# A change to a kernel

A Trainium2 kernel in Tile for eight cores. Each change is traced through the code before it is run; then its result is given, and at the end why.

## The inputs

From the reference program:

~~~python
kernel_name = 'mk_seq_postln_d1_jaxref_r8_13f5da'
~~~

The reference program's inputs, by name, type and shape, before any split over the cores:

~~~text
L0_attn_hidden_states: bfloat16 [2, 512, 512]
L0_attn_w_in: bfloat16 [1284, 512]
L0_attn_conv_w: bfloat16 [768, 4]
L0_attn_conv_b: bfloat16 [768]
L0_attn_A_log: bfloat16 [4]
L0_attn_D: bfloat16 [4]
L0_attn_dt_bias: bfloat16 [4]
L0_attn_w_out: bfloat16 [512, 512]
L0_attn_ln1_w: bfloat16 [512]
L0_attn_ln2_w: bfloat16 [512]
L0_attn_gate_w: bfloat16 [1792, 512]
L0_attn_up_w: bfloat16 [1792, 512]
L0_attn_down_w: bfloat16 [512, 1792]
L0_ffn_w_gate: bfloat16 [8, 170, 64]
L0_ffn_w_up: bfloat16 [8, 170, 64]
L0_ffn_w_down: bfloat16 [8, 64, 170]
~~~

## The kernel

This version passes the check below. Parts that the changes do not touch are left out, as marked.

~~~python
from contextlib import ExitStack
import numpy as np
import concourse.bass as bass
import concourse.tile as tile
from concourse import mybir
from concourse.libnrt import ArmIdentity
from concourse.replica_groups import get_dma_mask_from_physical
F32 = mybir.dt.float32
BF16 = mybir.dt.bfloat16
ALU = mybir.AluOpType
ACT = mybir.ActivationFunctionType
EPS = 1e-5
_TRIPLES = [(1, 2, 3), (1, 4, 5), (1, 7, 6), (2, 4, 6), (2, 5, 7), (3, 4, 7), (3, 6, 5)]
def _oct_signs():
    s = np.zeros((8, 8, 8))
    s[0, 0, 0] = 1.0
    for i in range(1, 8):
        s[0, i, i] = 1.0
        s[i, 0, i] = 1.0
        s[i, i, 0] = -1.0
    for a, b, c in _TRIPLES:
        for x, y, z in ((a, b, c), (b, c, a), (c, a, b)):
            s[x, y, z] = 1.0
            s[y, x, z] = -1.0
    return [[int(s[i ^ k, i, k]) for k in range(8)] for i in range(8)]
SIGN = _oct_signs()
ARRIVALS = (2, 4, 6, 1, 3, 5, 7)
SG = ((1, 1), (1, -1), (-1, 1), (-1, -1))
def input_shard_spec():
    return {}
def kernel(tc, ins, outs):
    nc = tc.nc
    P = "L0_attn_"
    ins = {k: v[tuple(slice(None) for _ in v.shape)] for k, v in ins.items()}
    out_d = outs[0][:, :, :].flatten_outer_dims()
    x_d = ins[P + "hidden_states"].flatten_outer_dims()
    w_in = ins[P + "w_in"]
    HV = (slice(0, 256), slice(256, 512))
# ... lines 39 to 45 left out
    ):
        def ps(name, dt=F32):
            return pp.tile([128, 512 if dt == F32 else 1024], dt, name=name, tag="b")
        def mm(out, lhsT, rhs, start, stop, **kw):
            nc.tensor.matmul(out, lhsT=lhsT, rhs=rhs, start=start, stop=stop, **kw)
        def ts(out, in0, s1, op0=ALU.mult, s2=None, op1=None, eng=None):
            kw = {} if op1 is None else {"op1": op1}
            (eng or nc.vector).tensor_scalar(out=out, in0=in0, scalar1=s1, scalar2=s2, op0=op0, **kw)
        def tt(out, in0, in1, op, eng=None):
            (eng or nc.vector).tensor_tensor(out=out, in0=in0, in1=in1, op=op)
        def rsqrt(out, a, b):
            tt(out, a, b, ALU.add, eng=nc.gpsimd)
            tt(out, out, nhalf[:], ALU.pow, eng=nc.gpsimd)
        def stt(out, in0, scalar, in1, op0, op1, **kw):
            nc.vector.scalar_tensor_tensor(out=out, in0=in0, scalar=scalar, in1=in1, op0=op0, op1=op1, **kw)
        def act(out, in_, func, **kw):
            nc.scalar.activation(out=out, in_=in_, func=func, **kw)
        ctx.enter_context(tc.manual_schedule(engines={
            mybir.EngineType.PE, mybir.EngineType.Activation, mybir.EngineType.DVE, mybir.EngineType.Pool,
            mybir.EngineType.SP}))
        LNEXP = "natural_log_exp_and_others"
        nc.scalar.preload_act_table_set(LNEXP)
        psp = nc.sync.partition_id()
        pa = nc.scalar.partition_id()
        xs = [ap.tile([128, 512], BF16, name=f"x{s}") for s in range(4)]
        for s, eng, pid in ((3, nc.sync, psp), (1, nc.scalar, pa), (2, nc.sync, psp), (0, nc.scalar, pa)):
            chunk = (pid + (s + 5)) % 8
            eng.dma_start(out=xs[s][:], in_=x_d[bass.ds(chunk * 128, 128), :])
        ones = wp.tile([128, 128], BF16, name="ones")
        nc.vector.memset(ones[:], 1.0)
        par = {n: wp.tile([128, w], BF16, name="par" + n) for n, w in (("c", 512), ("1", 128), ("d", 512), ("2", 128))}
        for t in par.values():
            nc.vector.memset(t[:], 0.0)
        heat = wp.tile([128, 512], BF16, name="heat")
        nc.vector.memset(heat[:], 0.0)
        def warm(n, cols=512):
            heatp = ps("heatp")
            for _ in range(n):
                mm(heatp[:, 0:cols], ones[:], heat[:, 0:cols], True, True)
        ident = wp.tile([128, 128], BF16, name="ident")
        nc.gpsimd.affine_select(out=ident[:], in_=ones[:], pattern=[[-1, 128]], compare_op=ALU.is_equal,
                                fill=0.0, base=0, channel_multiplier=1)
        cw = wp.tile([128, 6, 4], BF16, name="cw")
        cb = wp.tile([128, 768], BF16, name="cb")
        half1 = wp.tile([128, 128], BF16, name="half1")
        hp = wp.tile([128, 3, 4], BF16, name="hp")
        nc.vector.memset(half1[:], 0.5)
        nc.vector.memset(cb[:], 0.0)
        later = wp.tile([128, 128], BF16, name="later")
        tri = wp.tile([128, 128], BF16, name="tri")
        nc.gpsimd.affine_select(out=later[:], in_=ones[:], pattern=[[-1, 128]], compare_op=ALU.is_gt,
                                fill=0.0, base=0, channel_multiplier=1)
        nc.gpsimd.affine_select(out=tri[:], in_=ones[:], pattern=[[1, 128]], compare_op=ALU.is_ge,
                                fill=0.0, base=0, channel_multiplier=-1)
        nc.gpsimd.dma_start(out=par["c"][0:6, :], in_=ins[P + "conv_w"].rearrange("(g p) j -> g (p j)", p=128))
        nc.gpsimd.dma_start(out=par["1"][0:4, :], in_=ins[P + "ln1_w"].rearrange("(k p) -> k p", p=128))
        nc.gpsimd.dma_start(out=par["d"][0:4, :], in_=w_in[1280:1284, :])
        nc.gpsimd.dma_start(out=hp[:, 0, :], in_=ins[P + "dt_bias"].unsqueeze(0).to_broadcast([128, 4]))
        nc.gpsimd.dma_start(out=hp[:, 1, :], in_=ins[P + "A_log"].unsqueeze(0).to_broadcast([128, 4]))
        nc.gpsimd.dma_start(out=cb[0:1, :], in_=ins[P + "conv_b"].unsqueeze(0))
        diag = wp.tile([128, 24, 128], BF16, name="diag")
        cwf = cw[:].rearrange("p g j -> p (g j)")
        def diags(lo, hi):
            nc.gpsimd.affine_select(
                out=diag[:, lo:hi, :], in_=cwf[:, lo:hi].unsqueeze(2).to_broadcast([128, hi - lo, 128]),
                pattern=[[0, hi - lo], [-1, 128]], compare_op=ALU.is_equal, fill=0.0, base=0, channel_multiplier=1)
        wbx = wp.tile([128, 4, 256], BF16, name="wbx")
        wdt = wp.tile([128, 4, 4], BF16, name="wdt")
        wc = wp.tile([128, 4, 512], BF16, name="wc")
        wz = wp.tile([128, 4, 512], BF16, name="wz")
        wo = wp.tile([128, 4, 512], BF16, name="wo")
        nc.sync.dma_start_transpose(out=wbx[:], in_=w_in[512:768, :])
        nc.sync.dma_start_transpose(out=wc[:], in_=w_in[768:1280, :])
        nc.sync.dma_start_transpose(out=wz[:], in_=w_in[0:512, :])
        nc.sync.dma_start_transpose(out=wo[:], in_=ins[P + "w_out"][:, :])
        GR = [(0, 4), (4, 3), (7, 4), (11, 3)]
        wg = [wp.tile([128, 4, 896], BF16, name=f"wg{i}") for i in range(2)]
        wu = [wp.tile([128, 4, 896], BF16, name=f"wu{i}") for i in range(2)]
        wd = [wp.tile([128, 7, 512], BF16, name=f"wd{i}") for i in range(2)]
        for i in range(2):
            nc.sync.dma_start_transpose(out=wg[i][:], in_=ins[P + "gate_w"][i * 896:(i + 1) * 896, :])
            nc.sync.dma_start_transpose(out=wu[i][:], in_=ins[P + "up_w"][i * 896:(i + 1) * 896, :])
        for i in range(2):
            nc.sync.dma_start_transpose(out=wd[i][:], in_=ins[P + "down_w"][:, i * 896:(i + 1) * 896])
        og = wp.tile([85, 8, 128], BF16, name="og")
        ou = wp.tile([85, 8, 128], BF16, name="ou")
        oh = [wp.tile([85, 2, 512], BF16, name=f"oh{c}") for c in range(2)]
        def split_rows(c):
            nc.gpsimd.tensor_copy(out=oh[c][:].rearrange("p h (j d) -> p j h d", d=64),
                                  in_=(og, ou)[c][:].rearrange("p j (h d) -> p j h d", h=2))
        od = wp.tile([128, 4, 170], BF16, name="od")
        def load_up(t, n, lo, eng):
            eng.dma_start(out=t[:, lo:lo + 4, :], in_=ins[n].rearrange("j (p h) d -> p j (h d)", h=2)[:, lo:lo + 4, :])
        def load_down(lo, eng):
            eng.dma_start(out=od[:, lo:lo + 2, :],
                                in_=ins["L0_ffn_w_down"].rearrange("(a j) o d -> (j o) a d", j=2)[:, lo:lo + 2, :])
        pv = nc.vector.partition_id()
        steps = wp.tile([128, 7], F32, name="steps")
        nc.vector.memset(steps[:, 0:3], 0.0)
        nc.vector.memset(steps[:, 3:7], 1.0)
        mask = wp.tile([128, 4], F32, name="mask")
        nc.vector.tensor_copy(out=mask[:], in_=steps[:, bass.ds(pv % 4, 4)])
        eps1 = wp.tile([128, 1], F32, name="eps1")
        nc.vector.memset(eps1[:], EPS)
        every = ap.tile([128, 8, 512], BF16, name="every")
        sums = ap.tile([128, 3], F32, name="sums")
        nc.vector.memset(sums[:], 0.0)
        onesf = wp.tile([128, 128], F32, name="onesf")
        nc.vector.memset(onesf[:], 1.0)
        sgn = wp.tile([128, 2], F32, name="sgn")
# ... lines 156 to 159 left out
        xpre = ap.tile([128, 515], BF16, name="xpre")
        bpre = ap.tile([128, 515], BF16, name="bpre")
        cpre = ap.tile([128, 4, 131], BF16, name="cpre")
        nc.vector.memset(xpre[:, 0:3], 0.0)
        nc.vector.memset(bpre[:, 0:3], 0.0)
        Am = ap.tile([128, 8, 128], BF16, name="Am")
        Ar = ap.tile([128, 4, 128], BF16, name="Ar")
        odp = wp.tile([128, 4, 256], BF16, name="odp")
        nc.vector.memset(Ar[:], 0.0)
        nc.vector.memset(odp[:], 0.0)
        ss = ap.tile([128, 4], F32, name="ss")
        r1 = ap.tile([128, 4], F32, name="r1")
        junk = ap.tile([128, 512], F32, name="junk")
        junkv = ap.tile([128, 512], BF16, name="junkv")
        dg = wp.tile([128, 4, 128], BF16, name="dg")
        xtp = [ps("xt_ps") for k in range(5)]
        warm(8)
        def square(s, eng):
            if eng is nc.scalar:
                act(junk[:], xs[s][:], ACT.Square, accum_out=ss[:, s:s + 1])
            else:
                stt(junkv[:], xs[s][:], 1.0, xs[s][:], ALU.mult, ALU.mult, accum_out=ss[:, s:s + 1])
        ln1f = wp.tile([128, 4], F32, name="ln1f")
        xT = ap.tile([128, 4, 512], BF16, name="xT")
        def rscale(lo, hi):
            act(r1[:, lo:hi], ss[:, lo:hi], ACT.Ln, scale=1.0 / 512, bias=eps1[:])
            act(r1[:, lo:hi], r1[:, lo:hi], ACT.Exp, scale=-0.5)
        def diag_r(s):
            ts(dg[:, s, :], ident[:], r1[:, s:s + 1], ALU.mult, mask[:, s:s + 1], ALU.mult)
        def scaled_t(s):
            for k in range(4):
                mm(xtp[4 if s == 0 and k > 1 else s][:, k * 128:(k + 1) * 128], xs[s][:, k * 128:(k + 1) * 128], dg[:, s, :], True, True)
        def evac(s, eng, ks=(0, 1, 2, 3)):
            o = slice(s * 128, s * 128 + 128)
            if eng is nc.vector:
                n = len(ks)
                tt(xT[:, ks[0]:ks[0] + n, o], xtp[s][:, ks[0] * 128:(ks[0] + n) * 128].rearrange("p (k t) -> p k t", t=128),
                   ln1f[:, ks[0]:ks[0] + n].unsqueeze(2).to_broadcast([128, n, 128]), ALU.mult)
            else:
                for k in ks:
                    act(xT[:, k, o], xtp[s or 4][:, k * 128:(k + 1) * 128], ACT.Copy, scale=ln1f[:, k:k + 1])
        square(3, nc.scalar)
        square(1, nc.vector)
        rscale(3, 4)
        square(2, nc.scalar)
        diag_r(3)
        scaled_t(3)
        wdp = ps("wdp")
        for k in range(4):
            mm(wdp[:, k * 4:k * 4 + 4], par["d"][:, k * 128:(k + 1) * 128], ident[:, 0:4], True, True)
        mm(wdp[:, 16:20], par["1"][:], ident[:, 0:4], True, True)
        cr = par["c"][:].rearrange("g (p j) -> g j p", j=4)
        for j in range(4):
            mm(wdp[:, 24 + j * 6:30 + j * 6], cr[:, j, :], ident[:, 0:6], True, True)
        warm(3)
        square(0, nc.vector)
        rscale(1, 3)
        nc.scalar.copy(out=ln1f[:], in_=wdp[:, 16:20])
        nc.scalar.mul(out=cw[:].rearrange("p g j -> p j g"), in_=wdp[:, 24:48].rearrange("p (j g) -> p j g", j=4), mul=0.5)
        nc.scalar.copy(out=wdt[:].rearrange("p k h -> p (k h)"), in_=wdp[:, 0:16])
        nc.gpsimd.dma_start(out=hp[:, 2, :], in_=ins[P + "D"].unsqueeze(0).to_broadcast([128, 4]))
        nc.gpsimd.dma_start(out=par["2"][0:4, :], in_=ins[P + "ln2_w"].rearrange("(k p) -> k p", p=128))
        load_up(og, "L0_ffn_w_gate", 0, nc.gpsimd)
        diags(0, 8)
        diags(8, 24)
        load_up(ou, "L0_ffn_w_up", 0, nc.gpsimd)
        rscale(0, 1)
        for s in (2, 1, 0):
            diag_r(s)
            scaled_t(s)
        evac(3, nc.scalar)
        evac(2, nc.vector)
        evac(1, nc.vector)
        evac(0, nc.vector, (0, 1))
        evac(0, nc.scalar, (2, 3))
        load_up(og, "L0_ffn_w_gate", 4, nc.scalar)
        negA = wp.tile([128, 4], F32, name="negA")
        act(negA[:], hp[:, 1, :], ACT.Exp)
        dtp = ps("dtp")
        xp, bp = ps("xp"), ps("bp")
        for s in (3, 2, 1, 0):
            rows = slice(s * 128, (s + 1) * 128)
            for k in range(4):
                mm(dtp[:, s * 4:s * 4 + 4], xT[:, k, rows], wdt[:, k, :], k == 0, k == 3)
            for g, t in ((0, xp), (1, bp)):
                for k in range(4):
                    mm(t[:, rows], wbx[:, k, g * 128:(g + 1) * 128], xT[:, k, rows], k == 0, k == 3)
        v = ap.tile([128, 4, 4], F32, name="v")
        nv = ap.tile([128, 4, 4], F32, name="nv")
        dt = ap.tile([128, 4, 4], F32, name="dt")
        dtm = ap.tile([128, 4, 4], F32, name="dtm")
        a = ap.tile([128, 4, 4], F32, name="a")
        nA = wp.tile([128, 4, 4], F32, name="nA")
        ab = ap.tile([128, 16], BF16, name="ab")
        alo = ap.tile([128, 16], BF16, name="alo")
        af = a[:].rearrange("p s h -> p (s h)")
        stt(nA[:], mask[:].unsqueeze(2).to_broadcast([128, 4, 4]), -1.0, negA[:].unsqueeze(1).to_broadcast([128, 4, 4]),
            ALU.mult, ALU.mult)
        tt(v[:], dtp[:, 0:16].rearrange("p (s h) -> p s h", s=4), hp[:, 0, :].unsqueeze(1).to_broadcast([128, 4, 4]), ALU.add)
        stt(nv[:], v[:], -1.0, v[:], ALU.mult, ALU.min)
        act(nv[:], nv[:], ACT.Exp)
        act(nv[:], nv[:], ACT.Ln, bias=1.0)
        nc.scalar.preload_act_table_set("exp_and_others")
        stt(dt[:], v[:], 0.0, nv[:], ALU.max, ALU.add)
        tt(a[:], dt[:], nA[:], ALU.mult)
        aU = [ap.tile([128, 4, 128], BF16, name=f"aU{i}") for i in range(2)]
        nc.vector.tensor_copy(out=ab[:], in_=af)
        tt(alo[:], af, ab[:], ALU.subtract)
        for i, t in enumerate((ab, alo)):
            nc.gpsimd.affine_select(
                out=aU[i][:], in_=t[:, 12:16].unsqueeze(2).to_broadcast([128, 4, 128]),
                pattern=[[0, 4], [1, 128]], compare_op=ALU.is_ge, fill=0.0, base=0, channel_multiplier=-1)
        dI = wp.tile([128, 4, 128], BF16, name="dI")
        nc.gpsimd.affine_select(
            out=dI[:], in_=hp[:, 2, :].unsqueeze(2).to_broadcast([128, 4, 128]),
            pattern=[[0, 4], [-1, 128]], compare_op=ALU.is_equal, fill=0.0, base=0, channel_multiplier=1)
        load_up(ou, "L0_ffn_w_up", 4, nc.gpsimd)
        nc.vector.tensor_copy(out=xpre[:, 3:515], in_=xp[:])
        nc.scalar.copy(out=bpre[:, 3:515], in_=bp[:])
        tt(dtm[:], dt[:], mask[:].unsqueeze(2).to_broadcast([128, 4, 4]), ALU.mult)
        ln2f = wp.tile([128, 4], F32, name="ln2f")
        mm(dtp[:, 16:20], par["2"][:], ident[:, 0:4], True, True)
        nc.scalar.copy(out=ln2f[:], in_=dtp[:, 16:20])
        cps = [ps("c_ps") for hh in range(2)]
        for hh in range(2):
            for h in range(2):
                for k in range(4):
                    hd_ = hh * 2 + h
                    mm(cps[hh][:, h * 131:(h + 1) * 131], wc[:, k, hd_ * 128:(hd_ + 1) * 128], xT[:, k, 381:512], k == 0, k == 3)
        nc.vector.tensor_copy(out=cpre[:, 0:2, :], in_=cps[0][:, 0:262].rearrange("p (h q) -> p h q", h=2))
        nc.scalar.copy(out=cpre[:, 2:4, :], in_=cps[1][:, 0:262].rearrange("p (h q) -> p h q", h=2))
        sc = ap.tile([128, 3], F32, name="sc")
        tht = ap.tile([128, 6], F32, name="tht")
        sud = ap.tile([128, 1], F32, name="sud")
        isud = ap.tile([128, 1], F32, name="isud")
        raw = {n: wp.tile([128, w], BF16, name="raw" + n) for n, w in (("1", 1360), ("m", 512), ("r", 512))}
        low = {n: wp.tile([128, w], BF16, name="low" + n) for n, w in (("1", 1360), ("m", 512), ("r", 512))}
        nhalf = wp.tile([128, 1], F32, name="nhalf")
        nc.vector.memset(nhalf[:], -0.5)
        W1 = {sg: wp.tile([128, 4, 340], BF16, name=f"W1{n}") for n, sg in enumerate(SG)}
        Wm = {sg: wp.tile([128, 8, 64], BF16, name=f"Wm{n}") for n, sg in enumerate((1, -1))}
        Wr = {sg: wp.tile([128, 8, 64], BF16, name=f"Wr{n}") for n, sg in enumerate(SG)}
        def sum_parts():
            part = ap.tile([128, 3, 3], BF16, name="part")
            rest = ap.tile([128, 3], F32, name="rest")
            nc.vector.tensor_copy(out=part[:, 0, :], in_=sums[:])
            tt(rest[:], sums[:], part[:, 0, :], ALU.subtract)
            nc.vector.tensor_copy(out=part[:, 1, :], in_=rest[:])
            tt(part[:, 2, :], rest[:], part[:, 1, :], ALU.subtract)
            return part
        def scales(part):
            tot = ps("tot")
            for i in range(3):
                mm(tot[:, 0:3], ones[:], part[:, i, :], i == 0, i == 2)
            ts(sc[:], tot[:, 0:3], 1.0 / 87040)
            ts(tht[:, 0:3], sc[:], 0.5)
            ts(tht[:, 3:6], sc[:], -0.5)
            tt(sud[:], sc[:, 1:2], sc[:, 2:3], ALU.mult)
            nc.vector.reciprocal(out=isud[:], in_=sud[:])
        def rows_down():
            wf = od[:].rearrange("p a (q h) -> p a h q", h=2)
            cp = nc.gpsimd.tensor_copy
            cp(out=odp[:, :, 0:85], in_=wf[:, :, 0, :])
            cp(out=odp[:, :, 85:128], in_=wf[:, :, 1, 0:43])
            for o in (128, 192):
                cp(out=odp[:, :, o:o + 42], in_=wf[:, :, 1, 43:85])
        def oct_up(a_):
            o = ps("ot_ps", BF16)
            for c in range(2):
                for half in range(2):
                    n = 2 * c + half
                    nc.tensor.transpose(o[:, n * 86:n * 86 + 85],
                                        oh[c][:, half, a_ * 128:(a_ + 1) * 128], ident[0:85, 0:85])
            return o
        def oct_down(blk):
            t = ps("dt_ps", BF16)
            for a_ in range(4):
                nc.tensor.transpose(t[:, a_ * 128:(a_ + 1) * 128], odp[:, a_, blk * 128:(blk + 1) * 128], ident[:])
            return t
        def ternary(out, n, c, view=None, eng=None):
            v = view or (lambda t: t)
            ts(v(low[n][:]), v(raw[n][:]), tht[:, 3 + c:4 + c], ALU.is_lt, eng=eng)
            ts(v(out), v(raw[n][:]), tht[:, c:c + 1], ALU.is_gt, eng=eng)
        def ev_act(o, i):
            nc.scalar.copy(out=o, in_=i)
        def ev_dve(o, i):
            nc.vector.tensor_copy(out=o, in_=i)
        def flat(t):
            return t[:].rearrange("p j d -> p (j d)")
        xt = ap.tile([128, 4, 128], BF16, name="xt")
        bt = ap.tile([128, 3, 128], BF16, name="bt")
        bT = ap.tile([128, 128], BF16, name="bT")
        cT = ap.tile([128, 512], BF16, name="cT")
        xcp = ps("xc_ps")
        for s in range(4):
            o = xcp[:, s * 128:(s + 1) * 128]
            for j in range(4):
                mm(o, xpre[:, s * 128 + j:s * 128 + j + 128], diag[:, j, :], j == 0, False)
            mm(o, half1[:], cb[:, 0:128], False, True)
        wsp = ps("wsp")
        for i, t in enumerate((ab, alo)):
            mm(wsp[:, 0:12], later[:], t[:, 0:12], i == 0, False)
            mm(wsp[:, 0:8], ones[:], t[:, 4:12], False, False)
            mm(wsp[:, 0:4], ones[:], t[:, 8:12], False, i == 1)
        segp = ps("segp")
        csp = ps("csp")
        aUf = [t[:].rearrange("p h q -> p (h q)") for t in aU]
        mm(segp[:], later[:], aUf[0], True, False)
        mm(segp[:], later[:], aUf[1], False, True)
        mm(csp[:], ones[:], aUf[0], True, False)
        mm(csp[:], ones[:], aUf[1], False, True)
        bcp = ps("bc_ps")
        o = bcp[:, 384:512]
        for j in range(4):
            mm(o, diag[:, 4 + j, :], bpre[:, 384 + j:512 + j], j == 0, False)
        mm(o, cb[:, 128:256], half1[:], False, True)
        for s in range(3):
            o = bcp[:, s * 128:(s + 1) * 128]
            for j in range(4):
                mm(o, bpre[:, s * 128 + j:s * 128 + j + 128], diag[:, 4 + j, :], j == 0, False)
            mm(o, half1[:], cb[:, 128:256], False, True)
        ccp = [ps("cc_ps") for _ in range(2)]
        for h in range(4):
            o = ccp[h // 2][:, (h % 2) * 128:(h % 2) * 128 + 128]
            for j in range(4):
                mm(o, diag[:, 8 + h * 4 + j, :], cpre[:, h, j:j + 128], j == 0, False)
            mm(o, cb[:, 256 + h * 128:384 + h * 128], half1[:], False, True)
        zt = [ps("z_ps") for _ in range(2)]
        def zproj(hs):
            for h in hs:
                for k in range(4):
                    mm(zt[h // 2][:, (h % 2) * 128:(h % 2) * 128 + 128], wz[:, k, h * 128:(h + 1) * 128], xT[:, k, 384:512], k == 0, k == 3)
        wt = ap.tile([128, 12], F32, name="wt")
        L = ap.tile([128, 4, 128], BF16, name="L")
        Lf = L[:].rearrange("p h q -> p (h q)")
        E = ap.tile([128, 512], BF16, name="E")
        th = ap.tile([128, 512], F32, name="th")
        junkb = ap.tile([128, 1024], BF16, name="junkb")
        act(junkb[0:85, :], og[:].rearrange("p j e -> p (j e)"), ACT.Abs, accum_out=sums[0:85, 0:1])
        act(th[:], xcp[:], ACT.Tanh)
        stt(xt[:].rearrange("p s c -> p (s c)"), th[:], 1.0, xcp[:], ALU.add, ALU.mult)
        act(wt[:], wsp[:, 0:12], ACT.Exp)
        tt(wt[:], wt[:], dtm[:].rearrange("p s h -> p (s h)")[:, 0:12], ALU.mult)
        xw = ap.tile([128, 3, 4, 128], BF16, name="xw")
        tt(xw[:, 0], xt[:, 0, :].unsqueeze(1).to_broadcast([128, 4, 128]),
           wt[:, 0:4].unsqueeze(2).to_broadcast([128, 4, 128]), ALU.mult, eng=nc.gpsimd)
        split_rows(0)
        load_down(0, nc.gpsimd)
        act(Lf, segp[:], ACT.Exp)
        act(E[:], csp[:], ACT.Exp)
        nc.scalar.preload_act_table_set("silu_and_others")
        for s in (2, 1):
            for h in range(4):
                ts(xw[:, s, h, :], xt[:, s, :], wt[:, s * 4 + h:s * 4 + h + 1])
        act(bt[:].rearrange("p s c -> p (s c)"), bcp[:, 0:384], ACT.Silu, scale=2.0)
        act(bT[:], bcp[:, 384:512], ACT.Silu, scale=2.0)
        for h in range(4):
            stt(L[:, h, :], L[:, h, :], dt[:, 3, h:h + 1], tri[:], ALU.mult, ALU.mult)
        stp = ps("stp")
        for n, s in enumerate((2, 0, 1)):
            mm(stp[:], bt[:, s, :], xw[:, s, :, :].rearrange("p h c -> p (h c)"), n == 0, n == 2)
        cE = ap.tile([128, 512], BF16, name="cE")
        att = ap.tile([128, 512], BF16, name="att")
        prev = ap.tile([128, 512], BF16, name="prev")
        zs = ap.tile([128, 512], F32, name="zs")
        yz = ap.tile([128, 512], BF16, name="yz")
# ... lines 426 to 433 left out
        nc.scalar.copy(out=prev[:], in_=stp[:])
# ... lines 435 to 450 left out
        for hf in range(2):
# ... lines 452 to 454 left out
        ssa = ap.tile([128, 2], F32, name="ssa")
        r2 = ap.tile([128, 1], F32, name="r2")
        h2 = ap.tile([128, 512], BF16, name="h2")
# ... lines 458 to 464 left out
        h2T = ap.tile([128, 4, 128], BF16, name="h2T")
# ... lines 466 to 468 left out
        for k in range(4):
            nc.tensor.transpose(h2p[k // 2][:, (k % 2) * 128:(k % 2) * 128 + 128], h2[:, k * 128:(k + 1) * 128], ident[:])
        for k in (0, 2, 1, 3):
            o = h2p[k // 2][:, (k % 2) * 128:(k % 2) * 128 + 128]
            if k < 2:
                ts(h2T[:, k, :], o, ln2f[:, k:k + 1])
            else:
                act(h2T[:, k, :], o, ACT.Copy, scale=ln2f[:, k:k + 1])
        for a_ in range(4):
            (ev_dve if a_ % 2 else ev_act)(
                raw["1"][:, a_ * 340:(a_ + 1) * 340].rearrange("p (n c) -> p n c", n=4),
                ots[a_][:, 0:344].rearrange("p (n c) -> p n c", n=4)[:, :, 0:85])
        mp = hps
        def mlp_up(i):
            m0, n = GR[i]
            gt, ut = ps("g_ps"), ps("u_ps")
            for w, t in ((wg, gt), (wu, ut)):
                for m in range(m0, m0 + n):
                    for k in range(4):
                        mm(t[:, (m - m0) * 128:(m - m0 + 1) * 128], w[m // 7][:, k, (m % 7) * 128:(m % 7) * 128 + 128], h2T[:, k, :],
                           k == 0, k == 3)
            return gt, ut
        def mlp_down(groups, hf):
            for i in groups:
                m0, n = GR[i]
                for m in range(n):
                    q = m0 + m
                    mm(mp[hf][:, 0:256], ams[i][:, m * 128:(m + 1) * 128], wd[q // 7][:, q % 7, HV[hf]], False, q == 13,
                       skip_group_check=True)
        def mlp_act(i):
            n = GR[i][1] * 128
            sg = ap.tile([128, 512], F32, name="sg", bufs=2)
            act(sg[:, 0:n], gu_[i][0][:, 0:n], ACT.Silu)
            return sg
        def mlp_mul(i, sg):
            n = GR[i][1] * 128
            am = ap.tile([128, 512], BF16, name="am", bufs=4)
            tt(am[:, 0:n], gu_[i][1][:, 0:n], sg[:, 0:n], ALU.mult)
            return am
        gu_ = [mlp_up(0)]
        for i in range(2):
            mm(hps[i][:, 0:256], ident[:], xs[3][:, HV[i]], False, False, skip_group_check=True)
        act(junkb[:, 0:680], od[:].rearrange("p a d -> p (a d)"), ACT.Abs, accum_out=sums[:, 2:3])
        part = sum_parts()
        rows_down()
# ... lines 514 to 525 left out
        ev_act(raw["m"][:], dm[:, 0:512])
        ternary(flat(Wr[1, 1]), "r", 2, eng=nc.gpsimd)
        tt(flat(Wr[1, 1]), flat(Wr[1, 1]), low["r"][:], ALU.subtract, eng=nc.gpsimd)
        ams = [mlp_mul(0, sg)]
        gu_.append(mlp_up(1))
        sg = mlp_act(1)
        tt(w1[1, 1], w1[1, 1], low["1"][:], ALU.subtract)
        ams.append(mlp_mul(1, sg))
        ts(w1[1, -1], w1[1, 1], sgn[:, 0:1])
        act(w1[-1, 1], w1[1, 1], ACT.Copy, scale=sgn[:, 1:2])
        gu_.append(mlp_up(2))
        sg = mlp_act(2)
        ternary(flat(Wm[1]), "m", 2)
        tt(flat(Wm[1]), flat(Wm[1]), low["m"][:], ALU.subtract)
        ams.append(mlp_mul(2, sg))
        ts(flat(Wm[-1]), flat(Wm[1]), -1.0)
        gu_.append(mlp_up(3))
        sg = mlp_act(3)
        ams.append(mlp_mul(3, sg))
        act(w1[-1, -1], w1[1, 1], ACT.Copy, scale=-1.0)
        mlp_down((0, 1), 0)
        mlp_down((0, 1), 1)
        mlp_down((2, 3), 0)
        mlp_down((2, 3), 1)
        def moments(name, halves):
            st = ap.tile([128, 2, 6], F32, name=name + "st")
            for i in range(2):
                nc.vector.bn_stats(out=st[:, i, :], in_=halves(i))
            mv = ap.tile([128, 2], F32, name=name + "mv")
            nc.vector.bn_aggr(out=mv[:], in_=st[:].rearrange("p i s -> p (i s)"))
            return mv
        mv1 = moments("l1", lambda i: mp[i][:, 0:256])
        rs1 = ap.tile([128, 1], F32, name="rs1")
        scg = ap.tile([128, 1], F32, name="scg")
        unit = ap.tile([128, 1], F32, name="unit")
        unit2 = ap.tile([128, 1], F32, name="unit2")
        lnu = ap.tile([128, 1], F32, name="lnu")
        x2b = ap.tile([128, 512], BF16, name="x2b")
        x2s = ap.tile([128, 512], BF16, name="x2s")
        xq = ap.tile([128, 512], BF16, name="xq")
        x2T = [ap.tile([128, 512], BF16, name=f"x2T{i}") for i in range(2)]
        warm(4)
        def transpose_x2(src, dst):
            for i in range(2):
                t = ps("x2_ps", BF16)
                for m in (2 * i, 2 * i + 1):
                    nc.tensor.transpose(t[:, (m % 2) * 128:(m % 2) * 128 + 128], src[:, m * 128:(m + 1) * 128], ident[:])
                if i:
                    act(dst[:, HV[i]], t[:, 0:256], ACT.Copy, scale=-1.0)
                else:
                    ev_dve(dst[:, HV[i]], t[:, 0:256])
# ... lines 577 to 590 left out
        amT = ap.tile([128, 8, 128], BF16, name="amT")
        arT = ap.tile([128, 4, 128], BF16, name="arT")
        fp = [ps("fp") for _ in range(2)]
        started = [False, False]
        def gate_up(k, between=None):
# ... lines 596 to 603 left out
            sg = ap.tile([128, 170], F32, name="osg", bufs=2)
# ... lines 605 to 608 left out
            tt(Ar[:, k // 2, (k % 2) * 64:(k % 2) * 64 + 42], t[:, 298:340], sg[:, 128:170], ALU.mult)
        def trans(src, dst, evac):
            t = ps("at_ps", BF16)
            nc.tensor.transpose(t[:, 0:128], src, ident[:])
            evac(dst, t[:, 0:128])
        def down(lhs, w, last=False, hfs=(0, 1)):
            for hf in hfs:
                for k in range(4 * hf, 4 * hf + 4):
                    mm(fp[hf][:, (k % 4) * 64:(k % 4) * 64 + 64], lhs, w(k), not started[hf], last and k % 4 == 3,
                       skip_group_check=True)
                    started[hf] = True
        def residual():
            for hf in range(2):
                mm(fp[hf][:, 0:256], ident[:], xq[:, HV[hf]], False, False, skip_group_check=True)
        def down_main(i, hfs=(0, 1)):
            down(amT[:, i, :], lambda k: Wm[SIGN[i][k]][:, i ^ k, :], hfs=hfs)
        def down_rem(m, last=False, hfs=(0, 1)):
            down(arT[:, m, :], lambda k: Wr[SIGN[2 * m][k], SIGN[2 * m + 1][k]][:, (2 * m) ^ k, :], last, hfs)
        def tmain(k, evac=None):
            trans(Am[:, k, :], amT[:, k, :], evac or (ev_dve if k % 2 else ev_act))
        def trem(m, evac=ev_dve):
            trans(Ar[:, m, :], arT[:, m, :], evac)
        gate_up(0)
# ... lines 632 to 666 left out
        for hf in range(2):
            down_main(7, hfs=(hf,))
            down_rem(3, last=True, hfs=(hf,))
        mine = ap.tile([128, 512], BF16, name="mine")
        mv2 = moments("l2", lambda i: fp[i][:, 0:256])
        rs2 = ap.tile([128, 1], F32, name="rs2")
        cen = ap.tile([128, 512], F32, name="cen")
        act(rs2[:], mv2[:, 1:2], ACT.Ln, scale=unit2[:], bias=eps1[:])
        act(rs2[:], rs2[:], ACT.Exp, scale=-0.5, bias=lnu[:])
        for hf in range(2):
# ... lines 677 to 697 left out
~~~

## The check

Each version is built for the chip and then run in the instruction-level simulator with its race detector on. The run must end, and the outputs must be finite and agree with the reference within bounds. A version can fail by a data race, a semaphore race, a deadlock, NaN or inf, wrong values, a read of memory that it has not written, or a refusal by the build. The simulator fills memory that was never written with NaN and refuses most reads of bytes that still belong to an earlier tile. Tile gives a tile its slot at its first write; tiles of one tag take their slots in the order in which the code first writes them, while other ready work may be reordered; a deadlock over slots is found when the kernel is built.

## Change 1, to the kernel above

~~~diff
--- before.py
+++ after.py
@@ -65,17 +65,19 @@
             mybir.EngineType.SP}))
         LNEXP = "natural_log_exp_and_others"
         nc.scalar.preload_act_table_set(LNEXP)
-        psp = nc.sync.partition_id()
+        wbx = wp.tile([128, 4, 256], BF16, name="wbx")
+        nc.sync.dma_start_transpose(out=wbx[:], in_=w_in[512:768, :])
         pa = nc.scalar.partition_id()
+        pg = nc.gpsimd.partition_id()
         xs = [ap.tile([128, 512], BF16, name=f"x{s}") for s in range(4)]
-        for s, eng, pid in ((3, nc.sync, psp), (1, nc.scalar, pa), (2, nc.sync, psp), (0, nc.scalar, pa)):
+        for s, eng, pid in ((3, nc.scalar, pa), (2, nc.gpsimd, pg), (1, nc.scalar, pa), (0, nc.gpsimd, pg)):
             chunk = (pid + (s + 5)) % 8
             eng.dma_start(out=xs[s][:], in_=x_d[bass.ds(chunk * 128, 128), :])
         ones = wp.tile([128, 128], BF16, name="ones")
         nc.vector.memset(ones[:], 1.0)
         par = {n: wp.tile([128, w], BF16, name="par" + n) for n, w in (("c", 512), ("1", 128), ("d", 512), ("2", 128))}
-        for t in par.values():
-            nc.vector.memset(t[:], 0.0)
+        for n in ("1", "d", "c", "2"):
+            nc.vector.memset(par[n][:], 0.0)
         heat = wp.tile([128, 512], BF16, name="heat")
         nc.vector.memset(heat[:], 0.0)
         def warm(n, cols=512):
@@ -98,8 +100,8 @@
         nc.gpsimd.affine_select(out=tri[:], in_=ones[:], pattern=[[1, 128]], compare_op=ALU.is_ge,
                                 fill=0.0, base=0, channel_multiplier=-1)
         nc.gpsimd.dma_start(out=par["c"][0:6, :], in_=ins[P + "conv_w"].rearrange("(g p) j -> g (p j)", p=128))
-        nc.gpsimd.dma_start(out=par["1"][0:4, :], in_=ins[P + "ln1_w"].rearrange("(k p) -> k p", p=128))
-        nc.gpsimd.dma_start(out=par["d"][0:4, :], in_=w_in[1280:1284, :])
+        nc.scalar.dma_start(out=par["1"][0:4, :], in_=ins[P + "ln1_w"].rearrange("(k p) -> k p", p=128))
+        nc.scalar.dma_start(out=par["d"][0:4, :], in_=w_in[1280:1284, :])
         nc.gpsimd.dma_start(out=hp[:, 0, :], in_=ins[P + "dt_bias"].unsqueeze(0).to_broadcast([128, 4]))
         nc.gpsimd.dma_start(out=hp[:, 1, :], in_=ins[P + "A_log"].unsqueeze(0).to_broadcast([128, 4]))
         nc.gpsimd.dma_start(out=cb[0:1, :], in_=ins[P + "conv_b"].unsqueeze(0))
@@ -109,24 +111,23 @@
             nc.gpsimd.affine_select(
                 out=diag[:, lo:hi, :], in_=cwf[:, lo:hi].unsqueeze(2).to_broadcast([128, hi - lo, 128]),
                 pattern=[[0, hi - lo], [-1, 128]], compare_op=ALU.is_equal, fill=0.0, base=0, channel_multiplier=1)
-        wbx = wp.tile([128, 4, 256], BF16, name="wbx")
         wdt = wp.tile([128, 4, 4], BF16, name="wdt")
         wc = wp.tile([128, 4, 512], BF16, name="wc")
         wz = wp.tile([128, 4, 512], BF16, name="wz")
         wo = wp.tile([128, 4, 512], BF16, name="wo")
-        nc.sync.dma_start_transpose(out=wbx[:], in_=w_in[512:768, :])
         nc.sync.dma_start_transpose(out=wc[:], in_=w_in[768:1280, :])
         nc.sync.dma_start_transpose(out=wz[:], in_=w_in[0:512, :])
         nc.sync.dma_start_transpose(out=wo[:], in_=ins[P + "w_out"][:, :])
         GR = [(0, 4), (4, 3), (7, 4), (11, 3)]
         wg = [wp.tile([128, 4, 896], BF16, name=f"wg{i}") for i in range(2)]
         wu = [wp.tile([128, 4, 896], BF16, name=f"wu{i}") for i in range(2)]
-        wd = [wp.tile([128, 7, 512], BF16, name=f"wd{i}") for i in range(2)]
+        WD = (10, 4)
+        wd = [wp.tile([128, n, 512], BF16, name=f"wd{i}") for i, n in enumerate(WD)]
         for i in range(2):
             nc.sync.dma_start_transpose(out=wg[i][:], in_=ins[P + "gate_w"][i * 896:(i + 1) * 896, :])
             nc.sync.dma_start_transpose(out=wu[i][:], in_=ins[P + "up_w"][i * 896:(i + 1) * 896, :])
-        for i in range(2):
-            nc.sync.dma_start_transpose(out=wd[i][:], in_=ins[P + "down_w"][:, i * 896:(i + 1) * 896])
+        for i, c0 in enumerate((0, WD[0] * 128)):
+            nc.sync.dma_start_transpose(out=wd[i][:], in_=ins[P + "down_w"][:, c0:c0 + WD[i] * 128])
         og = wp.tile([85, 8, 128], BF16, name="og")
         ou = wp.tile([85, 8, 128], BF16, name="ou")
         oh = [wp.tile([85, 2, 512], BF16, name=f"oh{c}") for c in range(2)]
@@ -172,78 +173,79 @@
         junk = ap.tile([128, 512], F32, name="junk")
         junkv = ap.tile([128, 512], BF16, name="junkv")
         dg = wp.tile([128, 4, 128], BF16, name="dg")
-        xtp = [ps("xt_ps") for k in range(5)]
+        xtp = {s: ps("xt_ps", BF16) for s in (2, 1)}
+        own = [ps("own_ps") for _ in range(2)]
+        xtp[0] = ps("xt_ps", BF16)
         warm(8)
-        def square(s, eng):
-            if eng is nc.scalar:
-                act(junk[:], xs[s][:], ACT.Square, accum_out=ss[:, s:s + 1])
-            else:
-                stt(junkv[:], xs[s][:], 1.0, xs[s][:], ALU.mult, ALU.mult, accum_out=ss[:, s:s + 1])
         ln1f = wp.tile([128, 4], F32, name="ln1f")
         xT = ap.tile([128, 4, 512], BF16, name="xT")
-        def rscale(lo, hi):
-            act(r1[:, lo:hi], ss[:, lo:hi], ACT.Ln, scale=1.0 / 512, bias=eps1[:])
-            act(r1[:, lo:hi], r1[:, lo:hi], ACT.Exp, scale=-0.5)
-        def diag_r(s):
-            ts(dg[:, s, :], ident[:], r1[:, s:s + 1], ALU.mult, mask[:, s:s + 1], ALU.mult)
-        def scaled_t(s):
+        r3 = ap.tile([128, 1], F32, name="r3")
+        nc.vector.memset(r1[:, 3:4], 1.0)
+        def square(s):
+            act(junk[:], xs[s][:], ACT.Square, accum_out=ss[:, s:s + 1])
+        def rscale(out, lo, hi):
+            act(out, ss[:, lo:hi], ACT.Ln, scale=1.0 / 512, bias=eps1[:])
+            act(out, out, ACT.Exp, scale=-0.5)
+        def diag_r(s, r_):
+            ts(dg[:, s, :], ident[:], r_, ALU.mult, mask[:, s:s + 1], ALU.mult)
+        def plain_t(s):
             for k in range(4):
-                mm(xtp[4 if s == 0 and k > 1 else s][:, k * 128:(k + 1) * 128], xs[s][:, k * 128:(k + 1) * 128], dg[:, s, :], True, True)
-        def evac(s, eng, ks=(0, 1, 2, 3)):
-            o = slice(s * 128, s * 128 + 128)
-            if eng is nc.vector:
-                n = len(ks)
-                tt(xT[:, ks[0]:ks[0] + n, o], xtp[s][:, ks[0] * 128:(ks[0] + n) * 128].rearrange("p (k t) -> p k t", t=128),
-                   ln1f[:, ks[0]:ks[0] + n].unsqueeze(2).to_broadcast([128, n, 128]), ALU.mult)
-            else:
-                for k in ks:
-                    act(xT[:, k, o], xtp[s or 4][:, k * 128:(k + 1) * 128], ACT.Copy, scale=ln1f[:, k:k + 1])
-        square(3, nc.scalar)
-        square(1, nc.vector)
-        rscale(3, 4)
-        square(2, nc.scalar)
-        diag_r(3)
-        scaled_t(3)
+                nc.tensor.transpose(xtp[s][:, k * 128:(k + 1) * 128], xs[s][:, k * 128:(k + 1) * 128], ident[:])
+        def evac(s, src, ks):
+            n = len(ks)
+            tt(xT[:, ks[0]:ks[0] + n, s * 128:s * 128 + 128], src.rearrange("p (k t) -> p k t", t=128),
+               ln1f[:, ks[0]:ks[0] + n].unsqueeze(2).to_broadcast([128, n, 128]), ALU.mult)
+        square(3)
+        rscale(r3[:], 3, 4)
+        square(2)
         wdp = ps("wdp")
+        mm(wdp[:, 16:20], par["1"][:], ident[:, 0:4], True, True)
+        nc.vector.tensor_copy(out=ln1f[:], in_=wdp[:, 16:20])
+        plain_t(2)
+        plain_t(1)
+        evac(2, xtp[2][:, 0:512], (0, 1, 2, 3))
         for k in range(4):
             mm(wdp[:, k * 4:k * 4 + 4], par["d"][:, k * 128:(k + 1) * 128], ident[:, 0:4], True, True)
-        mm(wdp[:, 16:20], par["1"][:], ident[:, 0:4], True, True)
-        cr = par["c"][:].rearrange("g (p j) -> g j p", j=4)
-        for j in range(4):
-            mm(wdp[:, 24 + j * 6:30 + j * 6], cr[:, j, :], ident[:, 0:6], True, True)
-        warm(3)
-        square(0, nc.vector)
-        rscale(1, 3)
-        nc.scalar.copy(out=ln1f[:], in_=wdp[:, 16:20])
-        nc.scalar.mul(out=cw[:].rearrange("p g j -> p j g"), in_=wdp[:, 24:48].rearrange("p (j g) -> p j g", j=4), mul=0.5)
-        nc.scalar.copy(out=wdt[:].rearrange("p k h -> p (k h)"), in_=wdp[:, 0:16])
+        plain_t(0)
+        diag_r(3, r3[:])
+        for k in range(4):
+            mm(own[k // 2][:, (k % 2) * 128:(k % 2) * 128 + 128], xs[3][:, k * 128:(k + 1) * 128], dg[:, 3, :], True, True)
+        evac(1, xtp[1][:, 0:512], (0, 1, 2, 3))
+        square(1)
+        for k in (2, 3):
+            act(xT[:, k, 384:512], own[1][:, (k - 2) * 128:(k - 1) * 128], ACT.Copy, scale=ln1f[:, k:k + 1])
+        evac(3, own[0][:, 0:256], (0, 1))
+        evac(0, xtp[0][:, 0:512], (0, 1, 2, 3))
+        nc.vector.tensor_copy(out=wdt[:].rearrange("p k h -> p (k h)"), in_=wdp[:, 0:16])
+        square(0)
+        rscale(r1[:, 0:3], 0, 3)
         nc.gpsimd.dma_start(out=hp[:, 2, :], in_=ins[P + "D"].unsqueeze(0).to_broadcast([128, 4]))
         nc.gpsimd.dma_start(out=par["2"][0:4, :], in_=ins[P + "ln2_w"].rearrange("(k p) -> k p", p=128))
         load_up(og, "L0_ffn_w_gate", 0, nc.gpsimd)
         diags(0, 8)
         diags(8, 24)
         load_up(ou, "L0_ffn_w_up", 0, nc.gpsimd)
-        rscale(0, 1)
-        for s in (2, 1, 0):
-            diag_r(s)
-            scaled_t(s)
-        evac(3, nc.scalar)
-        evac(2, nc.vector)
-        evac(1, nc.vector)
-        evac(0, nc.vector, (0, 1))
-        evac(0, nc.scalar, (2, 3))
         load_up(og, "L0_ffn_w_gate", 4, nc.scalar)
         negA = wp.tile([128, 4], F32, name="negA")
         act(negA[:], hp[:, 1, :], ACT.Exp)
         dtp = ps("dtp")
         xp, bp = ps("xp"), ps("bp")
-        for s in (3, 2, 1, 0):
+        for s in (2, 1, 3, 0):
             rows = slice(s * 128, (s + 1) * 128)
-            for k in range(4):
-                mm(dtp[:, s * 4:s * 4 + 4], xT[:, k, rows], wdt[:, k, :], k == 0, k == 3)
             for g, t in ((0, xp), (1, bp)):
                 for k in range(4):
                     mm(t[:, rows], wbx[:, k, g * 128:(g + 1) * 128], xT[:, k, rows], k == 0, k == 3)
+        for s in range(4):
+            for k in range(4):
+                mm(dtp[:, s * 4:s * 4 + 4], xT[:, k, s * 128:(s + 1) * 128], wdt[:, k, :], k == 0, k == 3)
+        cr = par["c"][:].rearrange("g (p j) -> g j p", j=4)
+        for j in range(4):
+            mm(wdp[:, 24 + j * 6:30 + j * 6], cr[:, j, :], ident[:, 0:6], True, True)
+        ts(cw[:].rearrange("p g j -> p j g"), wdp[:, 24:48].rearrange("p (j g) -> p j g", j=4), 0.5)
+        nc.scalar.copy(out=xpre[:, 387:515], in_=xp[:, 384:512])
+        nc.scalar.copy(out=bpre[:, 387:515], in_=bp[:, 384:512])
+        rbp = ps("rbp")
+        rb = ap.tile([128, 384], BF16, name="rb")
         v = ap.tile([128, 4, 4], F32, name="v")
         nv = ap.tile([128, 4, 4], F32, name="nv")
         dt = ap.tile([128, 4, 4], F32, name="dt")
@@ -255,11 +257,24 @@
         af = a[:].rearrange("p s h -> p (s h)")
         stt(nA[:], mask[:].unsqueeze(2).to_broadcast([128, 4, 4]), -1.0, negA[:].unsqueeze(1).to_broadcast([128, 4, 4]),
             ALU.mult, ALU.mult)
-        tt(v[:], dtp[:, 0:16].rearrange("p (s h) -> p s h", s=4), hp[:, 0, :].unsqueeze(1).to_broadcast([128, 4, 4]), ALU.add)
+        tt(v[:], dtp[:, 0:16].rearrange("p (s h) -> p s h", s=4), r1[:].unsqueeze(2).to_broadcast([128, 4, 4]), ALU.mult)
+        tt(v[:], v[:], hp[:, 0, :].unsqueeze(1).to_broadcast([128, 4, 4]), ALU.add)
         stt(nv[:], v[:], -1.0, v[:], ALU.mult, ALU.min)
+        for s in (0, 1, 2):
+            diag_r(s, r1[:, s:s + 1])
+        cps = [ps("c_ps") for hh in range(2)]
+        for hh in range(2):
+            for h in range(2):
+                for k in range(4):
+                    hd_ = hh * 2 + h
+                    mm(cps[hh][:, h * 131:(h + 1) * 131], wc[:, k, hd_ * 128:(hd_ + 1) * 128], xT[:, k, 381:512], k == 0, k == 3)
+            if hh == 0:
+                mm(rbp[:, 0:384], ones[:], dg[:, 0:3, :].rearrange("p s t -> p (s t)"), True, True)
         act(nv[:], nv[:], ACT.Exp)
         act(nv[:], nv[:], ACT.Ln, bias=1.0)
+        nc.scalar.copy(out=rb[:], in_=rbp[:, 0:384])
         nc.scalar.preload_act_table_set("exp_and_others")
+        tt(xpre[:, 3:387], xp[:, 0:384], rb[:], ALU.mult)
         stt(dt[:], v[:], 0.0, nv[:], ALU.max, ALU.add)
         tt(a[:], dt[:], nA[:], ALU.mult)
         aU = [ap.tile([128, 4, 128], BF16, name=f"aU{i}") for i in range(2)]
@@ -274,20 +289,13 @@
             out=dI[:], in_=hp[:, 2, :].unsqueeze(2).to_broadcast([128, 4, 128]),
             pattern=[[0, 4], [-1, 128]], compare_op=ALU.is_equal, fill=0.0, base=0, channel_multiplier=1)
         load_up(ou, "L0_ffn_w_up", 4, nc.gpsimd)
-        nc.vector.tensor_copy(out=xpre[:, 3:515], in_=xp[:])
-        nc.scalar.copy(out=bpre[:, 3:515], in_=bp[:])
+        tt(bpre[:, 3:387], bp[:, 0:384], rb[:], ALU.mult)
         tt(dtm[:], dt[:], mask[:].unsqueeze(2).to_broadcast([128, 4, 4]), ALU.mult)
         ln2f = wp.tile([128, 4], F32, name="ln2f")
-        mm(dtp[:, 16:20], par["2"][:], ident[:, 0:4], True, True)
-        nc.scalar.copy(out=ln2f[:], in_=dtp[:, 16:20])
-        cps = [ps("c_ps") for hh in range(2)]
-        for hh in range(2):
-            for h in range(2):
-                for k in range(4):
-                    hd_ = hh * 2 + h
-                    mm(cps[hh][:, h * 131:(h + 1) * 131], wc[:, k, hd_ * 128:(hd_ + 1) * 128], xT[:, k, 381:512], k == 0, k == 3)
-        nc.vector.tensor_copy(out=cpre[:, 0:2, :], in_=cps[0][:, 0:262].rearrange("p (h q) -> p h q", h=2))
-        nc.scalar.copy(out=cpre[:, 2:4, :], in_=cps[1][:, 0:262].rearrange("p (h q) -> p h q", h=2))
+        for hh, cp in ((0, nc.vector.tensor_copy), (1, nc.scalar.copy)):
+            c3 = cps[hh][:, 0:262].rearrange("p (h q) -> p h q", h=2)
+            cp(out=cpre[:, 2 * hh:2 * hh + 2, 3:131], in_=c3[:, :, 3:131])
+            tt(cpre[:, 2 * hh:2 * hh + 2, 0:3], c3[:, :, 0:3], rb[:, 381:384].unsqueeze(1).to_broadcast([128, 2, 3]), ALU.mult)
         sc = ap.tile([128, 3], F32, name="sc")
         tht = ap.tile([128, 6], F32, name="tht")
         sud = ap.tile([128, 1], F32, name="sud")
@@ -361,6 +369,7 @@
             mm(wsp[:, 0:12], later[:], t[:, 0:12], i == 0, False)
             mm(wsp[:, 0:8], ones[:], t[:, 4:12], False, False)
             mm(wsp[:, 0:4], ones[:], t[:, 8:12], False, i == 1)
+        mm(wsp[:, 16:20], par["2"][:], ident[:, 0:4], True, True)
         segp = ps("segp")
         csp = ps("csp")
         aUf = [t[:].rearrange("p h q -> p (h q)") for t in aU]
@@ -399,6 +408,7 @@
         act(th[:], xcp[:], ACT.Tanh)
         stt(xt[:].rearrange("p s c -> p (s c)"), th[:], 1.0, xcp[:], ALU.add, ALU.mult)
         act(wt[:], wsp[:, 0:12], ACT.Exp)
+        nc.scalar.copy(out=ln2f[:], in_=wsp[:, 16:20])
         tt(wt[:], wt[:], dtm[:].rearrange("p s h -> p (s h)")[:, 0:12], ALU.mult)
         xw = ap.tile([128, 3, 4, 128], BF16, name="xw")
         tt(xw[:, 0], xt[:, 0, :].unsqueeze(1).to_broadcast([128, 4, 128]),
@@ -488,13 +498,12 @@
                         mm(t[:, (m - m0) * 128:(m - m0 + 1) * 128], w[m // 7][:, k, (m % 7) * 128:(m % 7) * 128 + 128], h2T[:, k, :],
                            k == 0, k == 3)
             return gt, ut
-        def mlp_down(groups, hf):
-            for i in groups:
-                m0, n = GR[i]
-                for m in range(n):
-                    q = m0 + m
-                    mm(mp[hf][:, 0:256], ams[i][:, m * 128:(m + 1) * 128], wd[q // 7][:, q % 7, HV[hf]], False, q == 13,
-                       skip_group_check=True)
+        def mlp_down(blocks, hf):
+            for q in blocks:
+                i = max(g for g in range(4) if GR[g][0] <= q)
+                m = q - GR[i][0]
+                mm(mp[hf][:, 0:256], ams[i][:, m * 128:(m + 1) * 128], wd[q // WD[0]][:, q % WD[0], HV[hf]], False, q == 13,
+                   skip_group_check=True)
         def mlp_act(i):
             n = GR[i][1] * 128
             sg = ap.tile([128, 512], F32, name="sg", bufs=2)
@@ -543,10 +552,9 @@
         sg = mlp_act(3)
         ams.append(mlp_mul(3, sg))
         act(w1[-1, -1], w1[1, 1], ACT.Copy, scale=-1.0)
-        mlp_down((0, 1), 0)
-        mlp_down((0, 1), 1)
-        mlp_down((2, 3), 0)
-        mlp_down((2, 3), 1)
+        for blocks in (range(0, 7), range(7, 10), range(10, 14)):
+            for hf in range(2):
+                mlp_down(blocks, hf)
         def moments(name, halves):
             st = ap.tile([128, 2, 6], F32, name=name + "st")
             for i in range(2):
~~~

### Trace

1. Hunks in order.
- 65: `wbx` and its transpose move to the top; chunk loads go to the Activation and Pool queues, with `pg` new; memsets of `par` reordered.
- 98: loads of `par["1"]` and `par["d"]` move to the Activation queue.
- 109: `wd` becomes 10 and 4 blocks.
- 172: `xtp` is a dict of three BF16 banks, plus two F32 `own` banks; new `r3`, `plain_t`; `evac` rewritten; `wdt` is copied by VectorE; the `cw` write leaves its old place; `wdp[:, 24:48]` is filled later; the projection runs xp/bp first, then dtp; new `rbp`, `rb`.
- 255: `v` is scaled by `r1`; `diag_r` for 0 to 2; `cps` moved up; `rb` copied; `xpre` scaled.
- 274: `bpre` and `cpre` scaled; the `ln2f` source moves.
- 361, 399: `wsp[:, 16:20]` holds ln2.
- 488, 543: `mlp_down` goes by block.

2. Top. The first transpose on SP now precedes the others on the same queue, so there is still one transposing stream. `pg` comes from Pool and is used by Pool DMAs; `pa` by Activation DMAs. `chunk = (pid + (s + 5)) % 8` is unchanged, so s=3 is the core's own chunk. All four `xs` tiles get a writer.

3. `par` loads. Do the DMAs land after the memsets? Both name `par[n]`, memset first in the code, and the dependency is on the tile whatever queue issues the DMA. That closes it.

4. `wd`. i=0 takes columns 0 to 1280 into 10 blocks; i=1 takes 1280 to 1792 into 4. In `mlp_down`, q=0 gives i=0, m=0, `wd[0]` block 0; q=7 gives i=2, m=0, `wd[0]` block 7; q=10 gives i=2, m=3, `wd[1]` block 0; q=13 gives i=3, m=2, `wd[1]` block 3. `GR` group 2 has 4 blocks (7 to 10), so m=3 exists. The stop flag on q=13 stays last in each half. In range.

5. PSUM banks in first-write order: heatp, wdp, xtp[2], xtp[1], xtp[0], own[0], own[1], xp, bp, dtp, cps[0], rbp, cps[1]. The pool's line is left out; with eight banks, bp needs heatp's, which nothing reads. dtp needs xtp[2]'s bank, free after `evac(2, ...)`. cps[0], rbp and cps[1] need xtp[1], xtp[0] and the own banks, whose VectorE and ScalarE readers precede `ts(cw...)` in the code. wdp stays held until that `ts`. No wait runs backwards among these.

6. Operand legality. Transposes write BF16 PSUM from BF16 `xs` with BF16 `ident`, in runs of 128. `evac` has one PSUM input and one SBUF input. `tt(xpre[:, 3:387], xp[:, 0:384], rb[:], ALU.mult)` likewise takes only one PSUM operand. These are accepted by the Trainium skill's "PSUM — Partial Sum Buffer".

7. Scaling arithmetic. For s=3, `dg[:, 3]` carries r3 and mask. `r1[:, 3:4]` is 1.0, so dtp column group 3 is not scaled twice. For s<3, xT is unscaled; rbp is `ones.T @ dg`, giving r·mask per column, applied to xp, bp, and the three halo columns 381 to 383 of cps. dtp for s<3 multiplies by `r1` with token as partition. Masking of v is lost, but `nA` and `dtm` both carry the mask. The values agree.

8. ln2 in wsp. `mm(wsp[:, 16:20], ..., True, True)` clears the bank's bits, but the group on columns 0 to 12 has ended by then and the data stays. `ln2f` copies it before use in h2T. Closed.

9. `r1` and `ss`. `rscale(r1[:, 0:3], 0, 3)` reads ss columns 0 to 2, written by squares 2, 1 and 0 before it. r3 reads column 3 after `square(3)`. Closed.

10. Moved writers: `wdt` is written by the VectorE copy of `wdp[:, 0:16]` before the dtp loop. `ln1f` is written before `evac(2, ...)`. Then `cw`. Its readers are in `diags`: `in_=cwf[:, lo:hi].unsqueeze(2)...`, with `cwf` a view of `cw`. Who fills `cw` before the calls? The old `nc.scalar.mul(out=cw[:]...)` stood above them and is removed. The new writer is `ts(cw[:].rearrange("p g j -> p j g"), wdp[:, 24:48]...)`, placed after the xp/bp and dtp loops.

11. Where are the calls? `diags(0, 8)` and `diags(8, 24)` remain unchanged after `load_up(og, "L0_ffn_w_gate", 0, nc.gpsimd)`, before `dtp = ps("dtp")`. So code order is: diags(0, 8) reads columns 0 to 7 of `cwf`, diags(8, 24) reads 8 to 23, and only then do the four `wdp[:, 24 + j * 6:...]` matmuls and the `ts` run. Could another line have written `cw`? The memsets beside its allocation are `half1` and `cb`; no printed line fills `cw`. Lines 156 to 159 are left out, as are later lines; none is assumed to.

12. Could dependency tracking put the read after the write? Dependencies follow code order, so the later `ts` is held behind the Pool reads (write after read), never the reverse. Pool is also in `manual_schedule`. All 24 diagonals would be built from bytes no one wrote; the simulator holds NaN there. `diag` then feeds every convolution matmul, so NaN would follow if the read itself were let through. Since a slot comes at first write, the tile has no slot of its own when read.

13. The rest: `load_up(og, ..., 4, nc.scalar)` and `negA` keep their order. `cpre` columns 0 to 2 and 3 to 130 both get writers; `xpre` and `bpre` columns 387 to 514 come from ScalarE copies, 3 to 386 from VectorE. No other gap.

14. Ranking. The `cw` read ahead of its only printed writer is certain on every schedule and is met early, on Pool. NaN downstream is its consequence, and a slot cycle from reading a tile before its first write is a less likely form. The forecast is a failure by a read of memory that was never written.

Verdict before the run: it reads memory that it has not written, or goes out of bounds (chance of passing: 3 in 100).

### Result

The version read memory that it had not written, or went out of bounds.

~~~text
concourse.bass_interp.WorkerFailure: Worker process crashed during simulation: 1 (exit code 1), 2 (exit code 1), 3 (exit code 1), 4 (exit code 1), 5 (exit code 1), 6 (exit code 1), 7 (exit code 1), 8 (exit code 1)
Worker 1 raised RuntimeError: Attempt to read data for sbuf tensor cw_134 (id: 18) accessed memory that's uninitialized
(The other workers' errors are in this exception's `raised`, and on stderr.)
~~~

## Trying a fix

Steps 10 to 12 found this fault. The message's cw_134 is the tile `cw`, first read by `diags(0, 8)` on Pool before `ts(cw[:]...)` writes it, on all eight workers. A repair must put both `diags` calls after that write, which keeps the new projection order.

~~~diff
--- before.py
+++ after.py
@@ -223,6 +223,4 @@
         nc.gpsimd.dma_start(out=par["2"][0:4, :], in_=ins[P + "ln2_w"].rearrange("(k p) -> k p", p=128))
         load_up(og, "L0_ffn_w_gate", 0, nc.gpsimd)
-        diags(0, 8)
-        diags(8, 24)
         load_up(ou, "L0_ffn_w_up", 0, nc.gpsimd)
         load_up(og, "L0_ffn_w_gate", 4, nc.scalar)
@@ -243,4 +241,6 @@
             mm(wdp[:, 24 + j * 6:30 + j * 6], cr[:, j, :], ident[:, 0:6], True, True)
         ts(cw[:].rearrange("p g j -> p j g"), wdp[:, 24:48].rearrange("p (j g) -> p j g", j=4), 0.5)
+        diags(0, 8)
+        diags(8, 24)
         nc.scalar.copy(out=xpre[:, 387:515], in_=xp[:, 384:512])
         nc.scalar.copy(out=bpre[:, 387:515], in_=bp[:, 384:512])
~~~

The `ts` fills all 24 columns of `cw`, and both Pool reads now follow it and wait for it. The first reader of `diag` is the later `xcp` loop, and nothing that the `ts` needs waits on those Pool reads, so no cycle arises. PSUM use is unchanged. What remains is a fault hidden behind the early stop: the new group in `wsp[:, 16:20]`, the deferred `r1` scaling, or a left-out line. Chance of passing: 85 in 100.

The patched version passed the check.

The run confirms that `cw` was the only fault the check met; the patched version was not run on a chip. The patch cures it: both reads now follow a write of all 24 columns. Moving the `cr` matmuls and the `ts` up would be another place to mend. No hunk was tested alone.

## Why change 1 failed

The deciding rule comes from the code and from Tile's dependency tracking in code order: in straight code, as here, a read depends on the writes traced before it, never on one traced after. Before the change, the write `nc.scalar.mul(out=cw[:]...)` stood above both `diags` calls and protected them.

A chip would be harmed too (not run): the code leaves the diagonals of the convolution weights made from whatever bytes lie in SBUF, with nothing to recompute them.

The trace in hindsight. Steps 10 and 11 decided it, and step 12 gives the right direction of the dependency. Its last sentence, "the tile has no slot of its own when read", is not borne out as a ground for a build failure. The message comes from simulation and names the tile as an sbuf tensor, so the kernel was built and the read had an address in `cw`; what it lacked was written bytes. That also settles step 14's doubt about "a slot cycle": none stopped the build. The patched version keeps the rescaling, the block split and the ln2 move, which supports steps 4, 7 and 8. Step 11 set the left-out lines aside openly; the message shows that nothing there had filled the bytes of `cw` that were read.

To carry over. When a change moves the write of a small table further down, find every reader, including those behind a view and inside a helper such as `diags`, and compare the place of each call with the new write. In Tile a call left above it gets no wait for that write.
